# A change to a kernel

A Trainium2 kernel in raw Bass. Each change is traced through the code before it is run; then its result is given, and at the end why.

## The inputs

From the reference program:

~~~python
kernel_name = 'mk_conv_attn_hybrid_d4_conv_nchw128_r4_6cc230'
~~~

The reference program's inputs, by name, type and shape:

~~~text
x: float32 [32, 32, 16, 16]
L0_conv_g: float32 [32]
L0_conv_w_qkv: float32 [384, 32]
L0_conv_mem_kv: float32 [2, 4, 32, 4]
L0_conv_w_out: float32 [32, 128]
L0_conv_b_out: float32 [32]
L1_conv_weight_comp: float32 [32, 169]
L1_conv_kpe: float32 [1, 1, 51, 51]
L2_attn_v_matrix: float32 [4, 8, 1, 32, 32]
L2_attn_q_matrix: float32 [4, 8, 1, 32, 32]
L2_ffn_router_w: float32 [32, 8]
L2_ffn_router_b: float32 [8]
L2_ffn_expert_w: float32 [8, 32, 32]
L2_ffn_expert_b: float32 [8, 32]
L3_attn_Wq: float32 [32, 32]
L3_attn_bq: float32 [32]
L3_attn_Wk: float32 [32, 32]
L3_attn_bk: float32 [32]
L3_attn_Wv: float32 [32, 32]
L3_attn_bv: float32 [32]
L3_attn_Wu: float32 [32, 64]
L3_attn_bu: float32 [64]
L3_attn_pos_w: float32 [1023]
L3_attn_ln_gamma: float32 [64]
L3_attn_ln_beta: float32 [64]
L3_attn_Wf: float32 [64, 32]
L3_attn_bf: float32 [32]
L3_ffn_ffn_w1: float32 [33, 19, 32, 128]
L3_ffn_ffn_b1: float32 [33, 19, 128]
L3_ffn_ffn_w2: float32 [33, 19, 128, 32]
L3_ffn_ffn_b2: float32 [33, 19, 32]
L3_ffn_wq: float32 [33, 19, 32, 32]
L3_ffn_wk: float32 [33, 19, 32, 32]
L3_ffn_wv: float32 [33, 19, 32, 32]
L3_ffn_wo: float32 [33, 19, 32, 32]
L3_ffn_attn_mask: bool [33, 19]
L3_ffn_ffn_mask: bool [33, 19]
~~~

## The kernel

This version passes the check below. Parts that the changes do not touch are left out, as marked.

~~~python
import concourse.bass as bass
import numpy as np
from concourse import mybir
from contextlib import ExitStack
F32 = mybir.dt.float32
BF16 = mybir.dt.bfloat16
I32 = mybir.dt.int32
ALU = mybir.AluOpType
ACT = mybir.ActivationFunctionType
AXX = mybir.AxisListType.X
B, C, H, W = 32, 32, 16, 16
N = H * W
J, G = 4, 8
S = N // 128
COLS = G * N
CH = 512
NCH = COLS // CH
QN = 4
NQ = N // QN
HEADS, DH = 4, 32
MEM = 4
KS, CONV_P = 51, 13
R = H - 1
CLASSES = 9
# ... lines 25 to 27 left out
E = 8
AH, AHD = 4, 8
NB, NOPS, HID = 33, 19, 128
EARLY = 128 + 2 * 23 * W + 384 + C + MEM + 128 + B + 2 + CONV_P ** 2
LASTING = 3 * 128 + AH * 32 + 32 + E + J + E + 2 * C + 9 + 7 * 128 + J * E + NOPS + NB + 1
EPS_GN, EPS_T, EPS_A = 1e-5, 1e-5, 1e-3
class Mem:
    pass
def gather_squares(pe, m, bank, sq, g, first, final):
    for q in range(QN):
# ... lines 38 to 57 stand in the diff
    n = len(parts)
    mean_ready = sem(name + "_mean_ready")
    centred = sem(name + "_centred")
# ... lines 61 to 63 left out
    inverted = sem(name + "_inverted")
    spread = sem(name + "_spread")
    scaled = sem(name + "_scaled")
    shifted = sem(name + "_shifted")
    ps = m.ps
# ... lines 69 to 71 left out
    def run_pe(pe):
# ... lines 73 to 78 left out
        for k in range(NCH):
            pe.wait_ge(squared, n * (k + 1))
            for g in (2 * k, 2 * k + 1):
# ... lines 82 to 88 stand in the diff
            dve.wait_ge(mean_ready, k + 1)
            if ready:
                ready(dve, k)
            for i in range(n):
# ... lines 93 to 100 stand in the diff
    def run_act(act):
        for k in range(NCH):
            for i in range(n):
# ... lines 104 to 106 left out
        act.activation(m.rstd[:, NQ:2 * NQ], ps[:, NCH, 0:NQ], ACT.Sqrt, bias=eps,
# ... lines 108 to 115 left out
    norm = Mem()
    norm.pe, norm.dve, norm.act, norm.done = run_pe, run_dve, run_act, scaled
    norm.shifted = shifted
    return norm
def instance_norm(nc, m, sem, name, src, dst, src_loaded, beside_sp, first_act=None, beside_pool=None, then_act=None):
# ... lines 121 to 124 left out
    done = sem(name + "_done")
    with nc.Block() as block:
        @block.vector
        def _(dve):
# ... lines 129 to 136 left out
            dve.reciprocal(m.inv8[:, :], m.std8[:, :]).then_inc(inv, 1)
            dve.wait_ge(inv, 1)
            for g in range(G):
                c = slice(g * N, (g + 1) * N)
                dve.tensor_scalar(dst[:, c], src[:, c], m.bag[:, 2 * g:2 * g + 1], m.inv8[:, g:g + 1],
                                  ALU.subtract, ALU.mult).then_inc(done, 1)
# ... lines 143 to 157 left out
def linear_attention(nc, m, sem):
    ps = m.ps
# ... lines 160 to 162 left out
    xn = m.tmpA
    squared = sem("la_squared")
    norm2_ready = sem("la_norm2_ready")
# ... lines 166 to 171 stand in the diff
    wvq_made = sem("la_wvq_made")
    classes = sem("la_classes")
    kmax_ready = sem("la_kmax_ready")
# ... lines 175 to 212 left out
    def tile(t, u):
        g, s = divmod(u, S)
        return t[:, :, :].rearrange("p (j g) n -> p j g n", j=J)[:, :, g, s * 128:(s + 1) * 128]
    def by_head(t):
        return t.rearrange("p (j h) -> p j h", j=J)
    with nc.Block() as block:
        @block.tensor
        def _(pe):
            for k in range(NCH):
                pe.wait_ge(squared, k + 1)
# ... lines 223 to 229 stand in the diff
            def project(w):
                p, u = order[w]
                j, g = unit(u)
                rows = slice(32 * j, 32 * j + 32)
                bank_free(pe, w)
                if p == "k":
                    mm = pe.matmul(ps[:, w % 4, :], m.wqkv[rows, 128:256], xn[rows, g * N:(g + 2) * N],
# ... lines 237 to 262 left out
            for w in range(3 * UN + LAG):
# ... lines 264 to 267 left out
                if w == UN + 5:
                    pe.wait_ge(memexp_done, 1)
                    pe.wait_ge(kt_copied, UN)
                    pe.transpose(ps[:, 4, 0:128], m.em[:, :], m.ident[:, :]).then_inc(memt_ready, 1)
# ... lines 272 to 306 left out
        def _(dve):
            own = sem("la_dve")
            dve.tensor_reduce(m.small[:, 0:1], m.memk[:, :], AXX, ALU.max).then_inc(memmax_ready, 1)
            dve.tensor_scalar(m.gs[:, :], m.gcol[:, :], float(C) ** 0.5, None, ALU.mult).then_inc(own, 1)
            dve.wait_ge(own, 1)
            dve.tensor_scalar(m.wqkv[:, :], m.wqkv[:, :], m.gs[:, 0:1], None, ALU.mult).then_inc(w_scaled, 1)
# ... lines 313 to 322 stand in the diff
            for u in range(UN):
                j, g = unit(u)
                b = j * G + g
# ... lines 326 to 332 left out
            dve.tensor_tensor(m.em[:, :].rearrange("p (b m) -> p b m", m=MEM),
                              m.memk[:, None, :].broadcast_to([128, B, MEM]),
                              m.knegmax[:, :, None].broadcast_to([128, B, MEM]), ALU.add).then_inc(memshift_done, 1)
            def normalise(u):
# ... lines 337 to 339 left out
                dve.tensor_reduce(by_head(m.qsum[:, st]), q, AXX, ALU.add).then_inc(qsum_ready, 1)
                dve.wait_ge(qsum_ready, u + 1)
                dve.reciprocal(m.qinv[:, st], m.qsum[:, st]).then_inc(qinv_ready, 1)
# ... lines 343 to 355 left out
            dve.tensor_reduce(m.memsum[:, :], m.em[:, :].rearrange("p (b m) -> p b m", m=MEM), AXX,
                              ALU.add).then_inc(memsum, 1)
            dve.wait_ge(memsum, 1)
            dve.wait_ge(kexp_done, 2 * UN)
            dve.tensor_tensor(m.ksum[:, :], m.ksum[:, :], m.memsum[:, :], ALU.add).then_inc(memsum, 1)
            dve.wait_ge(memsum, 2)
            dve.reciprocal(m.ksum[:, :], m.ksum[:, :]).then_inc(memsum, 1)
# ... lines 363 to 365 left out
            for q in range(B // 4):
                dve.wait_ge(ctx_ready, q + 1)
                dve.tensor_tensor(m.ct[:, 4 * q:4 * q + 4, :], ps[:, q % 4, :].rearrange("p (b d) -> p b d", b=4),
                                  m.blkone[:, None, :].broadcast_to([128, 4, 128]), ALU.mult).then_inc(ctx_copied, 1)
            dve.wait_ge(memsum, 4)
            dve.wait_ge(w2_ready, 1)
            dve.tensor_tensor(m.w2[:, :, :], ps[:, 4:6, :].rearrange("p a (b c) -> p (a b) c", c=C),
                              m.ksum[:, :, None].broadcast_to([128, B, C]), ALU.mult).then_inc(w2_scaled, 1)
            for k in range(NCH):
                c = slice(k * CH, (k + 1) * CH)
                dve.wait_ge(out_ready, k + 1)
                dve.scalar_tensor_tensor(m.x[:, c], ps[:, k, :], m.bout[:, 0:1], m.x[:, c],
                                         ALU.add, ALU.add).then_inc(added, 1)
        @block.scalar
        def _(act):
# ... lines 381 to 384 left out
            act.activation(m.rstd[:, NQ:2 * NQ], ps[:, 4, 0:NQ], ACT.Sqrt).then_inc(norm_ready, 1)
            def copy_transposed(p, u):
                j, g = unit(u)
                b = j * G + g
                if p == 0:
                    act.wait_ge(kt_ready, u + 1)
                    act.activation(ekt[:, b:b + 2, :].rearrange("p b n -> p (b n)"), ps[:, 4 + u % 4, :],
                                   ACT.Copy).then_inc(kt_copied, 1)
                else:
                    act.wait_ge(qt_ready, u + 1)
                    act.activation(tile(qf, u), ps[:, 4 + u % 4, :].rearrange("p (j n) -> p j n", j=J),
                                   ACT.Copy).then_inc(qt_copied, 1)
# ... lines 397 to 408 left out
            for u in range(UN + 4):
                if u < UN:
# ... lines 411 to 413 left out
                    act.activation(tile(vt, u), ps[:, (UN + 2 * u + 1) % 4, :].rearrange("p (j n) -> p j n", j=J),
                                   ACT.Copy).then_inc(v_copied, 1)
                if u == 2:
                    act.wait_ge(memt_ready, 1)
                    act.activation(m.emt[:, :], ps[:, 4, 0:128], ACT.Copy).then_inc(memt_copied, 1)
# ... lines 419 to 421 left out
        def _(sp):
            sp.wait_ge(classes, CLASSES)
            sp.dma_start(m.scratch_w, m.wclass[:, :, :]).then_inc(m.classes_stored, 16)
# ... lines 425 to 432 left out
        def _(pool):
# ... lines 434 to 440 left out
            for q, (lo, hi) in enumerate(CLASS_SPANS):
                n = hi - lo + 1
                pool.tensor_copy(m.wclass[:, :, R - hi:R - lo + 1],
                                 wc[:, CLASS0:CLASS0 + CLASSES, CLASS0 + q:CLASS0 + q + 1]
                                 .broadcast_to([C, CLASSES, n])).then_inc(classes, 1)
            pool.tensor_tensor(m.memv_b[:, :, :], m.memv[:, None, :].broadcast_to([128, B, 128]),
                               m.memmask[:, :, None].broadcast_to([128, B, 128]), ALU.mult).then_inc(memv_masked, 1)
            for u in range(UN):
                q = tile(qt, u).rearrange("p j (h d) -> p j h d", h=HEADS)
                pool.wait_ge(qinv_ready, u + 1)
                pool.tensor_tensor(q, q, by_head(m.qinv[:, 16 * u:16 * u + 16]).unsqueeze(3)
                                   .broadcast_to([128, J, HEADS, DH]), ALU.mult).then_inc(qnorm_done, 1)
def peripheral_convolution(nc, m, sem, d):
    ps = m.ps
    zt = m.tmpA
    T = m.big
# ... lines 457 to 471 left out
    with nc.Block() as block:
# ... lines 473 to 525 left out
        def _(act):
            for q in range(NCH):
                act.wait_ge(yt_ready, q + 1)
                act.activation(zt[:, :].rearrange("p (s g x) -> p g s x", s=S, g=G)[:, 2 * q:2 * q + 2],
                               ps[:, q, :].rearrange("p (g s x) -> p g s x", g=2, s=S),
                               ACT.Copy).then_inc(yt_copied, 1)
            for w in range(0, NT, 2):
                y, s = divmod(w, S)
                act.wait_ge(t_ready, w + 1)
                act.activation(T[:, s, y, :], ps[:, w % 4, :], ACT.Copy).then_inc(t_copied_a, 1)
            for ci in range(C // 4):
                act.wait_ge(out_ready, ci + 1)
                act.activation(m.co[:, ci, :], ps[:, (4 + ci) % 8, 0:N],
                               ACT.Copy).then_inc(out_copied, 1)
        @block.vector
        def _(dve):
            dve.wait_ge(turned, 1)
            dve.tensor_copy(m.kmat[:, :, :].rearrange("p s n -> p (s n)"), ps[:, 4, :]).then_inc(turned_copied, 1)
            for w in range(1, NT, 2):
                y, s = divmod(w, S)
                dve.wait_ge(t_ready, w + 1)
                dve.tensor_copy(T[:, s, y, :], ps[:, w % 4, :]).then_inc(t_copied_v, 1)
# ... lines 548 to 551 left out
            for k in range(NCH):
                c = slice(k * CH, (k + 1) * CH)
                dve.tensor_tensor(m.x[:, c], m.x[:, c], m.tmpB[:, c], ALU.add).then_inc(added, 1)
def linear_transformer(nc, m, sem):
    ps = m.ps
    zt = m.tmpA
    HALVES = range(2)
    GH = G // 2
# ... lines 560 to 562 left out
    zt_copied = sem("lt_zt_copied")
# ... lines 564 to 584 left out
    def bank_rg(hf):
        return ps[:, 5 + 2 * hf, 0:GH * 32]
    def by_batch(t):
        return t.rearrange("p (g d) -> p g d", g=GH)
    def spread(dve, dst, src):
        return dve.tensor_tensor(dst.rearrange("p g (j c) -> p g j c", j=J),
                                 src.unsqueeze(2).broadcast_to([128, GH, J, 32]),
                                 m.blkone[:, :].rearrange("p (j c) -> p j c", j=J).unsqueeze(1)
                                 .broadcast_to([128, GH, J, 32]), ALU.mult)
    norm = token_norm(m, sem, "ln1", [m.x], [m.z], EPS_T, m.blkmean)
    with nc.Block() as block:
        @block.tensor
# ... lines 597 to 610 stand in the diff
                                   zt[:, t * 128:(t + 1) * 128], zt[:, t * 128:(t + 1) * 128],
                                   start=(s == 0), stop=(s == S - 1))
                if g % GH == GH - 1:
                    mm.then_inc(g_ready[g // GH], 1)
            for L in range(LAYERS):
                for hf in HALVES:
                    pe.wait_ge(g_masked[hf], L + 1)
                    for g in range(GH * hf, GH * hf + GH):
# ... lines 619 to 622 left out
                for hf in HALVES:
                    pe.wait_ge(p_copied[hf], GH // 2 * (L + 1))
# ... lines 625 to 661 left out
        def _(dve):
            norm.dve(dve)
            for hf in HALVES:
                dve.wait_ge(g_ready[hf], 1)
                dve.tensor_tensor(half(gbd, hf), by_batch(ps[:, 5 + 2 * hf, :]),
                                  m.blkone[:, None, :].broadcast_to([128, GH, 128]), ALU.mult).then_inc(g_masked[hf], 1)
            for L in range(LAYERS):
                for hf in HALVES:
# ... lines 670 to 672 left out
                    dve.scalar_tensor_tensor(half(m.amat, hf), by_batch(bank_mw(hf)), 1.0 / (N * ZHEADS),
                                             m.ident32[:, None, :].broadcast_to([128, GH, 32]),
                                             ALU.mult, ALU.add).then_inc(a_made[hf], 1)
                    dve.wait_ge(a_made[hf], L + 1)
                    spread(dve, half(abd, hf), half(m.amat, hf)).then_inc(abd_made[hf], 1)
                if L < LAYERS - 1:
                    for hf in HALVES:
                        dve.wait_ge(g_ready[hf], L + 2)
                        spread(dve, half(gbd, hf), by_batch(bank_rg(hf))).then_inc(g_masked[hf], 1)
            for hf in HALVES:
                dve.wait_ge(wt_copied[hf], LAYERS)
                spread(dve, half(abd, hf), half(m.wt, hf)).then_inc(wbd_made[hf], 1)
# ... lines 685 to 687 left out
            for k in range(NCH):
                c = slice(k * CH, (k + 1) * CH)
                dve.wait_ge(out_ready, k + 1)
                dve.tensor_tensor(m.x[:, c], m.x[:, c], ps[:, (2, 3, 4, 6)[k], :], ALU.add).then_inc(added, 1)
        @block.scalar
        def _(act):
# ... lines 694 to 700 stand in the diff
                    act.wait_ge(p_ready[hf], NCH // 2 * L + q % (NCH // 2) + 1)
                    act.activation(m.pmat[:, 2 * q:2 * q + 2, :].rearrange("p g d -> p (g d)"), ps[:, q, :],
                                   ACT.Copy).then_inc(p_copied[hf], 1)
                for hf in HALVES:
                    if L < LAYERS - 1:
                        act.wait_ge(r_ready[hf], L + 1)
                        act.activation(half(m.rmat, hf), by_batch(bank_rg(hf)), ACT.Copy).then_inc(r_copied[hf], 1)
                    act.wait_ge(wt_ready[hf], L + 1)
                    act.activation(half(m.wt, hf), by_batch(bank_mw(hf)), ACT.Copy).then_inc(wt_copied[hf], 1)
def mixture_of_experts(nc, m, sem):
    ps = m.ps
# ... lines 712 to 727 left out
    def lots(t):
        return t.rearrange("p (t e) -> p t e", e=E)
    norm = token_norm(m, sem, "ln2", [m.x], [m.z], EPS_T, m.blkmean)
    with nc.Block() as block:
        @block.tensor
        def _(pe):
# ... lines 734 to 741 stand in the diff
            gt_ps = ps[:, 1:3, :].rearrange("p a n -> p (a n)").bitcast(BF16)
            for t in range(G * S):
                mm = pe.transpose(gt_ps[:, t * 128:(t + 1) * 128], m.gparts[:, t, :, :].rearrange("p a e -> p (a e)"),
# ... lines 745 to 772 left out
        def _(sp):
            sp.wait_ge(norm.done, NCH)
# ... lines 775 to 777 left out
        def add(dve, k):
            c = slice(k * CH, (k + 1) * CH)
            dve.wait_ge(out_ready, 2 * (k + 1))
            dve.tensor_tensor(m.x[:, c], m.x[:, c], ps[:, 6 + k % 2, :], ALU.add).then_inc(added, 1)
        @block.vector
        def _(dve):
            norm.dve(dve)
            n = 0
            def step(ins):
                nonlocal n
                ins.then_inc(steps, 1)
                n += 1
                dve.wait_ge(steps, n)
            l, k, one, sel = (lots(t) for t in (m.lg, m.key, m.one1, m.sel2))
# ... lines 792 to 798 stand in the diff
            step(dve.scalar_tensor_tensor(k, l, 0.0, rank, ALU.is_ge, ALU.mult))
            step(dve.tensor_reduce(st[:, 1, :], k, AXX, ALU.max))
            step(dve.tensor_tensor(one, k, st[:, 1, :].unsqueeze(2).broadcast_to(bc), ALU.is_equal))
            step(dve.scalar_tensor_tensor(k, one, -3.0e38, l, ALU.mult, ALU.add))
            step(dve.tensor_reduce(st[:, 3, :], k, AXX, ALU.max))
            step(dve.tensor_tensor(k, k, st[:, 3, :].unsqueeze(2).broadcast_to(bc), ALU.is_ge))
            step(dve.tensor_tensor(k, k, rank, ALU.mult))
            step(dve.tensor_reduce(st[:, 1, :], k, AXX, ALU.max))
            step(dve.tensor_tensor(sel, k, st[:, 1, :].unsqueeze(2).broadcast_to(bc), ALU.is_equal))
            step(dve.tensor_tensor(sel, sel, one, ALU.add))
# ... lines 809 to 834 left out
        def _(act):
# ... lines 836 to 839 left out
            for h in range(2):
                act.wait_ge(gt_ready, h + 1)
                act.activation(m.gt[:, h * 1024:(h + 1) * 1024], gt_ps[:, h * 1024:(h + 1) * 1024],
                               ACT.Copy).then_inc(gt_copied, 1)
# ... lines 844 to 846 left out
def squared_attention(nc, m, sem):
    ps = m.ps
# ... lines 849 to 851 left out
    exact = [m.tmpB, m.rstd]
# ... lines 853 to 886 left out
    norm = token_norm(m, sem, "ln3", [m.x], [m.z], EPS_T, m.blkmean)
    with nc.Block() as block:
# ... lines 889 to 899 left out
        @block.tensor
        def _(pe):
            norm.pe(pe)
# ... lines 903 to 915 stand in the diff
            pe.wait_ge(silu_done, 2 * NCH)
            pe.wait_ge(v_done, NCH)
# ... lines 918 to 933 left out
            def scores(u):
# ... lines 935 to 941 left out
                for s in range(S):
                    for k in range(2):
                        rows = slice(64 * k, 64 * k + 64)
# ... lines 945 to 948 left out
            def values(u0):
# ... lines 950 to 953 left out
                for k in range(2):
                    for s in range(S):
                        for u in (u0, u0 + 1):
                            g, hp, j = order[u]
                            h = 2 * hp + k
                            at = 0 if s == 0 else N
# ... lines 960 to 978 left out
        def _(dve):
            norm.dve(dve)
            for x in range(2):
                for k in range(NCH):
# ... lines 983 to 985 left out
                    dve.tensor_tensor(exact[x][:, c], exact[x][:, c], m.qkparts[:, x, 0, c],
                                      ALU.subtract).then_inc(split, 1)
                    dve.wait_ge(split, n + 2 * k + 1)
                    dve.tensor_copy(m.qkparts[:, x, 1, c], exact[x][:, c]).then_inc(split, 1)
                for k in range(NCH):
                    c = slice(k * CH, (k + 1) * CH)
                    dve.wait_ge(split, n + 2 * k + 2)
                    dve.tensor_tensor(m.qkparts[:, x, 2, c], exact[x][:, c], m.qkparts[:, x, 1, c],
                                      ALU.subtract).then_inc(split, 1)
                if x == 0:
# ... lines 996 to 1002 stand in the diff
                dve.tensor_copy(m.pa[:, k * CH:(k + 1) * CH], ps[:, 4 + k, :]).then_inc(pos_copied, 1)
            for w in range(0, len(arrangement), 2):
# ... lines 1005 to 1024 left out
        def _(act):
            norm.act(act)
            for x in range(2):
# ... lines 1028 to 1034 stand in the diff
            for k in range(NCH):
                c = slice(k * CH, (k + 1) * CH)
                act.wait_ge(v_biased, k + 1)
                act.activation(vtok[:, c], vtok[:, c], ACT.Silu).then_inc(v_done, 1)
            for w in range(1, len(arrangement), 2):
                act.wait_ge(arranged_ready, w + 1)
                act.activation(arranged_to(w), ps[:, w % 4, :], ACT.Copy).then_inc(arranged[1], 1)
            def silu(u):
# ... lines 1043 to 1045 left out
                act.activation(a, a, ACT.Silu, scale=1.0 / AHD).then_inc(act_done, 1)
# ... lines 1047 to 1069 left out
    norm = token_norm(m, sem, "sa_norm", [m.sa, m.pa], [m.sa, m.pa], EPS_A, m.blkmean64, gamma)
# ... lines 1071 to 1075 left out
    both = ((1, m.pa), (0, m.sa))
    last_norm = token_norm(m, sem, "ln4", [m.x], [m.h], EPS_T, m.blkmean,
                           ready=lambda eng, k: eng.wait_ge(summed, NCH + k + 1))
    with nc.Block() as block:
# ... lines 1080 to 1089 stand in the diff
                for i, part in enumerate((m.sa, m.pa)):
                    mm = pe.matmul(ps[:, k, :], m.wfbd[:, i, :], part[:, k * CH:(k + 1) * CH],
                                   start=(i == 0), stop=(i == 1))
# ... lines 1093 to 1095 left out
        def _(dve):
            norm.dve(dve)
            for w, (i, part) in enumerate(both):
                for k in range(NCH):
# ... lines 1100 to 1106 stand in the diff
                dve.tensor_tensor(m.x[:, c], m.x[:, c], z[:, c], ALU.add).then_inc(summed, 1)
            for k in range(NCH):
# ... lines 1109 to 1111 left out
                dve.tensor_tensor(m.x[:, c], m.x[:, c], m.tmpB[:, c], ALU.add).then_inc(summed, 1)
            last_norm.dve(dve)
        @block.scalar
        def _(act):
            norm.act(act)
# ... lines 1117 to 1121 left out
def routed_blocks(nc, m, sem):
    ps = m.ps
# ... lines 1124 to 1134 left out
    loaded = sem("rb_loaded")
# ... lines 1136 to 1171 left out
    with nc.Block() as block:
        @block.sync
        def _(sp):
            regs = registers(sp, "sp")
            state(sp, go["sp"], regs)
            with sp.While(lambda: sp.snap(regs[0]) < NB):
                at = sp.snap(regs[0], min_val=0, max_val=NB - 1) * NOPS + sp.snap(regs[1], min_val=0, max_val=NOPS - 1)
                at = sp.snap(at, min_val=0, max_val=NB * NOPS - 1)
                def row(t):
                    return t[bass.ds(at, 1)]
                sp.dma_start(m.w1[:, :], row(m.d_w1).broadcast_to([J, C, HID])).then_inc(up_loaded, 16)
                sp.dma_start(m.wsm[:, :, :].rearrange("d k (j c) -> d k j c", j=J),
                             row(m.d_small)[0].rearrange("d (k c) -> d k c", k=4)[:, :, None, :]
                             .broadcast_to([C, 4, J, C])).then_inc(matrices, 16)
                sp.dma_start(m.w2f[:, :], row(m.d_w2)[0]).then_inc(loaded, 16)
                sp.dma_start(m.b1[:, :], row(m.d_b1)[0]).then_inc(loaded, 16)
                sp.dma_start(m.b2[:, :], row(m.d_b2).broadcast_to([J, C, 1])).then_inc(loaded, 16)
                state(sp, go["sp"], regs)
        @block.tensor
        def _(pe):
            regs = registers(pe, "pe")
            def probe():
                pe.wait_ge(settled, 1)
                pe.transpose(ps[0:1, 0, 0:C], h[0:C, 0:1], m.ident[0:C, 0:C]).then_inc(probed, 1)
                pe.sem_clear(settled)
            def attention():
# ... lines 1198 to 1211 left out
                def scores(u):
# ... lines 1213 to 1219 left out
                    for s in range(S):
                        for i in range(2):
                            rows = slice(32 * (2 * jp + i), 32 * (2 * jp + i) + 32)
# ... lines 1223 to 1226 left out
                def transposes(u):
# ... lines 1228 to 1233 left out
                    for i in range(2):
                        for s in range(S):
                            for ms in range(S):
                                at = (2 * i + s) * N + ms * 128
# ... lines 1238 to 1240 left out
                def values(u):
# ... lines 1242 to 1246 left out
                    for part in range(2):
                        for s in range(S):
                            t = 2 * g + s
                            for i in range(2):
                                j = 2 * jp + i
                                rows = slice(32 * j, 32 * j + 32)
# ... lines 1253 to 1271 left out
            def feed_forward():
                pe.wait_ge(up_loaded, 16)
                def up(w):
                    k, j = divmod(w, J)
                    rows = slice(32 * j, 32 * j + 32)
# ... lines 1277 to 1282 left out
                for k in range(NCH):
                    for w in range(J * (k + 1), min(J * (k + 2), J * NCH)):
                        up(w)
                    if k == 0:
                        pe.wait_ge(loaded, 16 * NLOAD)
# ... lines 1288 to 1310 left out
        def _(act):
            regs = registers(act, "act")
            def clear(loads=False):
# ... lines 1314 to 1316 left out
                if loads:
                    act.wait_ge(matrices, 16)
                    act.wait_ge(up_loaded, 16)
                    act.wait_ge(loaded, 16 * NLOAD)
# ... lines 1321 to 1323 left out
            def attention():
                for k in range(NCH):
                    act.wait_ge(u_ready, k + 1)
                    act.activation(ut[:, k * CH:(k + 1) * CH], ps[:, 4 + k, :], ACT.Copy).then_inc(u_copied, 1)
                def copy_transposed(u):
# ... lines 1329 to 1331 left out
                    act.activation(m.ext[:, u % 2, 0:2 * N], ps[:, 4, :], ACT.Copy).then_inc(t_copied_a, 1)
# ... lines 1333 to 1347 left out
                for k in range(NCH):
                    act.wait_ge(y_ready, k + 1)
                    act.activation(h[:, k * CH:(k + 1) * CH], ps[:, k, :], ACT.Copy).then_inc(y_copied, 1)
# ... lines 1351 to 1355 left out
            def feed_forward():
                act.wait_ge(loaded, 16 * NLOAD)
# ... lines 1358 to 1382 left out
        def _(dve):
            regs = registers(dve, "dve")
            def choose():
                n = 0
                def step(ins):
                    nonlocal n
                    ins.then_inc(ctl, 1)
                    n += 1
                    dve.wait_ge(ctl, n)
# ... lines 1392 to 1407 left out
                dve.tensor_reduce(sc[:, 3:4], m.cand[:, :], AXX, ALU.add).then_inc(ctl, 1)
                dve.tensor_scalar(m.lim[:, :], sc[:, 2:3], -1.0, None, ALU.add).then_inc(ctl, 1)
                dve.tensor_scalar(m.state[:, 0:1], sc[:, 2:3], -1.0, float(TOP), ALU.mult, ALU.add).then_inc(ctl, 1)
                dve.tensor_scalar(m.state[:, 1:2], sc[:, 1:2], -1.0, float(TOP), ALU.mult, ALU.add).then_inc(ctl, 1)
# ... lines 1412 to 1419 left out
            def attention():
# ... lines 1421 to 1432 left out
                def normalise(g):
                    dve.wait_ge(pv_ready, 2 * (g + 1))
                    dve.reciprocal(m.rd[:, g % 2, :], ps[:, 6 + g % 2, N:2 * N]).then_inc(inv_done, 1)
# ... lines 1436 to 1452 left out
            def feed_forward():
                dve.wait_ge(loaded, 16 * NLOAD)
# ... lines 1455 to 1476 left out
    with nc.Block() as block:
        @block.vector
        def _(dve):
            for k in range(NCH):
                c = slice(k * CH, (k + 1) * CH)
                dve.tensor_tensor(m.x[:, c], m.x[:, c], h[:, c], ALU.add).then_inc(added, 1)
# ... lines 1483 to 1490 left out
def place(nc, m, ctx):
    def sb(name, shape, dt=F32):
        return ctx.enter_context(nc.sbuf_tensor(name, shape, dt))
    m.ps = ctx.enter_context(nc.psum_tensor("ps", [128, 8, CH], F32))
    R_ = sb("R", [128, 4 * B * N])
    P_ = sb("P", [128, 2 * COLS])
    Q_ = sb("Q", [128, 2 * COLS])
# ... lines 1498 to 1500 left out
    m.tmpB, m.rstd = Q_[:, 0:COLS], Q_[:, COLS:2 * COLS]
    def view(at, names, dims, dt=F32, base=R_):
        size = 1
        for d in dims:
            size *= d
        t = base[:, at:at + (size // 2 if dt == BF16 else size)]
        if dt != F32:
            t = t.bitcast(dt)
        if len(dims) == 1:
            return t
        letters = "abcde"[:len(dims)]
        kw = {letters[i]: dims[i] for i in range(1, len(dims))}
        return t.rearrange(f"p ({' '.join(letters)}) -> p {' '.join(letters)}", **kw)
# ... lines 1514 to 1520 left out
    at = 2 * r
# ... lines 1522 to 1530 left out
    at = 3 * r + COLS + 1024
# ... lines 1532 to 1534 left out
    at = 0
# ... lines 1536 to 1558 left out
    def packed(t, dims_of):
        out, at = [], 0
        for dims in dims_of:
            out.append(view(at, "", dims, base=t))
            at += int(np.prod(dims))
        assert at == t.shape[1]
        return out
    m.early = sb("early", [128, EARLY])
# ... lines 1567 to 1569 left out
    m.lasting = sb("lasting", [128, LASTING])
    (m.ident, m.blkone, m.causal, m.headmask, m.ident32, m.rank, m.jmask, m.rb, m.ebrep, m.bv, m.gam,
     m.bet, m.bu, m.bf, m.bqk, m.wqkbd, m.wvbd, m.rwbd, m.wubd, m.wfbd, revop, revstep) = packed(
        m.lasting, [[128], [128], [128], [AH, 32], [32], [E], [J], [E], [C], [C], [2], [2], [2], [1], [2],
# ... lines 1574 to 1580 stand in the diff
    m.sele32 = view(3 * r + 7168, "", [E, 128])
    m.ones32 = sb("ones32", [128, 32])
    m.eps = sb("eps", [128, 2])
    m.gs = sb("gs", [128, 1])
    m.small = sb("small", [128, 4])
    m.bst = sb("bst", [128, 6 * G])
    m.bag = sb("bag", [128, 2 * G])
    m.std8 = sb("std8", [128, G])
    m.inv8 = sb("inv8", [128, G])
    m.kmax = sb("kmax", [128, B])
    m.knegmax = sb("knegmax", [128, B])
    m.ksum = sb("ksum", [128, B])
    m.memsum = sb("memsum", [128, B])
    m.em = m.blkmean
    m.emt = m.blkmean64
    m.qmax, m.qsum, m.qinv = (m.z[:, i * 256:(i + 1) * 256] for i in range(3))
    m.w2 = view(0, "", [B, C], base=P_)
    m.wclass = view(COLS + 512, "", [CLASSES, 2 * R + 1], base=Q_)[0:C]
    m.bl = view(3 * r, "", [C, W])
    m.br = view(3 * r + CH, "", [C, W])
    m.bparts = (view(0, "", [3, CH], BF16, base=P_), view(3 * r + 3200, "", [3, CH], BF16))
    m.onehot = (view(3 * r + 3200 + 768, "", [23 * W], BF16), view(3 * r + 3200 + 768 + 192, "", [23 * W], BF16))
    m.kmat = view(2 * CH, "", [S, N], base=P_)
    m.ebpart = sb("ebpart", [128, 3, C], BF16)
    m.ebbd = sb("ebbd", [128, 3, 128], BF16)
    m.relt = sb("relt", [128, S, N])
    m.kmat_rev = m.relt
    m.wsm = view(COLS + 12 * N + 6 * CH + 2 * N + 1280, "", [4, 128])[0:C]
    m.w1 = view(0, "", [HID], base=m.early)
    m.w2f = view(128, "", [C], base=m.early)
    m.b1 = sb("b1", [128, 1])
    m.b2 = sb("b2", [128, 1])
# ... lines 1613 to 1632 left out
def load_first(nc, m, sem, d):
    x_loaded = [sem(f"ld_x_loaded_{k}") for k in range(NCH)]
    set_up = sem("ld_set_up")
    def start_sp(sp):
# ... lines 1637 to 1640 left out
        for s in range(S):
            for y in range(H // S):
                first = KS // 2 - R
                src = toeplitz_rows(d.kpe, (first + y + (S - 1 - s) * (H // S)) * KS + first, 1,
                                    (W, [[KS, H], [1, W]]))
                sp.dma_start(m.kmat_rev[16 * y:16 * y + 16, s, :].rearrange("p (y x) -> p y x", y=H),
                             src).then_inc(m.loaded_kpe, 16)
# ... lines 1648 to 1654 stand in the diff
    def set_values(pool):
        pool.memset(m.eps[:, 0:1], EPS_GN).then_inc(set_up, 1)
        pool.memset(m.eps[:, 1:2], EPS_A).then_inc(set_up, 1)
# ... lines 1658 to 1660 left out
def load_second(nc, m, sem, d):
    def start(sp):
        sp.dma_start(m.qv[:, :], d.qv).then_inc(m.loaded, 16)
        sp.dma_start(m.ew4[:, :, :], d.ew4).then_inc(m.loaded, 16)
        sp.dma_start(m.sele32[:, :, :], d.sele).then_inc(m.loaded, 16)
        sp.dma_start(m.masks[:, :, :], d.masks).then_inc(m.loaded, 16)
# ... lines 1667 to 1670 left out
    def first_parts(act):
        for s, t in enumerate((m.ol, m.orr)):
            act.activation(m.onehot[s][:, :], t[:, :], ACT.Copy).then_inc(cast, 1)
        act.wait_ge(m.loaded_classes, 16 * 16)
        for s in range(2):
            act.activation(m.bparts[s][:, 0, :], rest[s], ACT.Copy).then_inc(cast, 1)
    def second_parts(act):
        for s in range(2):
            act.wait_ge(left, s + 1)
            act.activation(m.bparts[s][:, 1, :], rest[s], ACT.Copy).then_inc(cast, 1)
# ... lines 1681 to 1689 left out
def prepare(dve, m, made):
    n = 0
    def step(ins):
        nonlocal n
        ins.then_inc(made, 1)
        n += 1
        dve.wait_ge(made, n)
    dve.wait_ge(m.loaded, 16 * 8)
# ... lines 1698 to 1715 left out
def conv_attn_hybrid(nc, d):
    m = Mem()
    with ExitStack() as ctx:
        def stages(*runs, last=False):
            sems = []
            with ExitStack() as own:
                def sem(name):
                    sems.append(own.enter_context(nc.semaphore(name)))
                    return sems[-1]
# ... lines 1725 to 1750 left out
        m.loaded = ctx.enter_context(nc.semaphore("loaded"))
# ... lines 1752 to 1758 left out
def constants():
# ... lines 1760 to 1762 left out
    out = {"ident": np.eye(128, dtype=f),
# ... lines 1764 to 1767 left out
           "ident32": (p[:, None] % 32 == np.arange(32)[None, :]).astype(f),
           "rank": np.broadcast_to(np.arange(E, 0, -1), (128, E)).astype(f),
           "revop": (64 - np.arange(NOPS))[None, :].astype(f),
           "revstep": (64 - np.arange(NB + 1))[None, :].astype(f)}
    part, j, e = p // 32, p // E % J, p % E
    live = part < 3
    out["jmask"] = (live[:, None] & (j[:, None] == np.arange(J))).astype(f)
    q = np.arange(2 * J)
    out["sele"] = (live[:, None, None] & (j[:, None, None] == q[None, :, None] // 2)
                   & (e[:, None, None] == 4 * (q[None, :, None] % 2) + p // C)).astype(f)
# ... lines 1778 to 1784 stand in the diff
    sel = np.zeros((3, AH, AHD, 2, 2, 2, 8, AHD), f)
    for x in range(2):
        for h in range(AH):
            for term, part_of in enumerate(terms[x]):
                sel[part_of, h, :, x, h // 2, h % 2, term, :] = np.eye(AHD)
    out["selqk"] = sel.reshape(96, 512)
    for name, first, lo in (("ol", 0, -R), ("orr", 1, -R + 8)):
        t = np.zeros((8, 16, 23, 16), f)
# ... lines 1793 to 1798 left out
def kernel(**inputs):
# ... lines 1800 to 1804 left out
    def tile(t):
        return np.tile(t, (J, 1))
# ... lines 1807 to 1811 left out
    def rows(t, n=128):
# ... lines 1813 to 1818 left out
    early = [c["exchange"], c["ol"], c["orr"], tile(a["L0_conv_w_qkv"].T), a["L0_conv_w_out"].T,
             a["L0_conv_mem_kv"][0].reshape(HEADS * DH, MEM),
             np.tile(a["L0_conv_mem_kv"][1].transpose(2, 0, 1).reshape(MEM, HEADS * DH), (B, 1)), c["memmask"],
             tile(a["L0_conv_g"].reshape(C, 1)), tile(a["L0_conv_b_out"].reshape(C, 1)),
             below(a["L1_conv_weight_comp"])]
    lasting = [c["ident"], c["blkone"], c["causal"], c["headmask"].reshape(128, -1), c["ident32"], c["rank"],
               c["jmask"], rows(a["L2_ffn_router_b"]), np.tile(eb, (128 // E, 1)), rows(a["L3_attn_bv"]),
# ... lines 1826 to 1860 left out
~~~

## The check

Each version is built for the chip and then run in the instruction-level simulator with its race detector on. The run must end, and the outputs must be finite and agree with the reference within bounds. A version can fail by a data race, a semaphore race, a deadlock, NaN or inf, wrong values, a read of memory that it has not written, or a refusal by the build. The simulator fills memory that was never written with NaN and refuses most reads of bytes that still belong to an earlier tile.

## Change 1, to the kernel above

~~~diff
--- before.py
+++ after.py
@@ -38,20 +38,18 @@
         mm = pe.matmul(m.ps[32 * q:32 * q + 32, bank, 0:NQ], m.gather[:, g, :],
                        sq[:, g * N + q * NQ:g * N + (q + 1) * NQ], start=first, stop=final)
     return mm
-SPREAD_SETS = ((0, 0, G // 2), (4, G // 2, G))
-BANKS_FREE = NCH // 2
 def spread_rows(pe, m, spread):
-    for bank, g0, g1 in SPREAD_SETS:
-        for g in range(g0, g1):
-            for q in range(QN):
-                mm = pe.matmul(m.ps[:, bank + q, (g - g0) * NQ:(g - g0 + 1) * NQ],
-                               m.scatter[32 * q:32 * q + 32, g, :], m.rstd[32 * q:32 * q + 32, 0:NQ],
-                               start=True, stop=True)
-        mm.then_inc(spread, 1)
+    for q in range(QN):
+        mm = pe.matmul(m.ps[:, q, :], m.scatter[32 * q:32 * q + 32, 0:128], m.rows[32 * q:32 * q + 32, :],
+                       start=True, stop=True)
+    mm.then_inc(spread, 1)
+def expand_rows(dve, m, inverted):
+    dve.wait_ge(inverted, 1)
+    return dve.tensor_tensor(m.rows[:, :].rearrange("p (g n) -> p g n", g=G),
+                             m.rstd[:, None, 0:NQ].broadcast_to([128, G, NQ]),
+                             m.scatter[:, 128:128 + G].unsqueeze(2).broadcast_to([128, G, NQ]), ALU.mult)
 def spread_chunk(m, k):
-    bank, g0, g1 = SPREAD_SETS[k // BANKS_FREE]
-    at = (2 * k - g0) * NQ
-    return m.ps[:, bank:bank + QN, at:at + 2 * NQ].rearrange("p q (g n) -> p g q n", g=2)
+    return m.ps[:, 0:QN, 2 * k * NQ:2 * (k + 1) * NQ].rearrange("p q (g n) -> p g q n", g=2)
 def by_quarter(t):
     return t.rearrange("p (g q n) -> p g q n", g=2, q=QN)
 def token_norm(m, sem, name, parts, outs, eps, mean_w, gamma=None, ready=None):
@@ -82,7 +80,7 @@
                 for i in range(n):
                     mm = gather_squares(pe, m, NCH, sq[i], g, g == 0 and i == 0, g == G - 1 and i == n - 1)
         mm.then_inc(var_ready, 1)
-        pe.wait_ge(inverted, 1)
+        pe.wait_ge(inverted, 2)
         spread_rows(pe, m, spread)
     def run_dve(dve):
         for k in range(NCH):
@@ -93,8 +91,9 @@
                 dve.tensor_tensor(ch(outs[i], k), ch(parts[i], k), ps[:, k, :], ALU.subtract).then_inc(centred, 1)
         dve.wait_ge(std_ready, 1)
         dve.reciprocal(m.rstd[:, 0:NQ], m.rstd[:, NQ:2 * NQ]).then_inc(inverted, 1)
+        expand_rows(dve, m, inverted).then_inc(inverted, 1)
         for k in range(NCH):
-            dve.wait_ge(spread, k // BANKS_FREE + 1)
+            dve.wait_ge(spread, 1)
             for i in range(n):
                 o = by_quarter(ch(outs[i], k))
                 dve.tensor_tensor(o, o, spread_chunk(m, k), ALU.mult).then_inc(scaled, 1)
@@ -166,6 +165,7 @@
     norm_ready = sem("la_norm_ready")
     inv_ready = sem("la_inv_ready")
     spread = sem("la_spread")
+    expanded = sem("la_expanded")
     w_scaled = sem("la_w_scaled")
     xn_ready = sem("la_xn_ready")
     proj_ready = sem("la_proj_ready")
@@ -223,7 +223,7 @@
                 for g in (2 * k, 2 * k + 1):
                     mm = gather_squares(pe, m, 4, m.tmpB, g, g == 0, g == G - 1)
             mm.then_inc(norm2_ready, 1)
-            pe.wait_ge(inv_ready, 2)
+            pe.wait_ge(expanded, 2)
             spread_rows(pe, m, spread)
             pe.wait_ge(w_scaled, 1)
             pe.wait_ge(xn_ready, NCH)
@@ -313,10 +313,11 @@
             dve.wait_ge(norm_ready, 1)
             dve.tensor_scalar(m.rstd[:, NQ:2 * NQ], m.rstd[:, NQ:2 * NQ], 1e-12, None, ALU.max).then_inc(inv_ready, 1)
             dve.wait_ge(inv_ready, 1)
-            dve.reciprocal(m.rstd[:, 0:NQ], m.rstd[:, NQ:2 * NQ]).then_inc(inv_ready, 1)
+            dve.reciprocal(m.rstd[:, 0:NQ], m.rstd[:, NQ:2 * NQ]).then_inc(expanded, 1)
+            expand_rows(dve, m, expanded).then_inc(expanded, 1)
             for k in range(NCH):
                 c = slice(k * CH, (k + 1) * CH)
-                dve.wait_ge(spread, k // BANKS_FREE + 1)
+                dve.wait_ge(spread, 1)
                 dve.tensor_tensor(by_quarter(xn[:, c]), by_quarter(m.z[:, c]), spread_chunk(m, k),
                                   ALU.mult).then_inc(xn_ready, 1)
             dve.wait_ge(memmax_ready, 1)
@@ -597,14 +598,14 @@
         def _(pe):
             norm.pe(pe)
             for q in range(NCH):
-                pe.wait_ge(norm.done, max(q + 1, BANKS_FREE))
+                pe.wait_ge(norm.done, q + 1)
                 for i in range(4):
                     t = 4 * q + i
-                    mm = pe.transpose(ps[:, q, i * 128:(i + 1) * 128], m.z[:, t * 128:(t + 1) * 128], m.ident[:, :])
+                    mm = pe.transpose(ps[:, 4 + q, i * 128:(i + 1) * 128], m.z[:, t * 128:(t + 1) * 128], m.ident[:, :])
                 mm.then_inc(zt_ready, 1)
             for g in range(G):
                 if g % 2 == 0:
-                    pe.wait_ge(zt_copied, g // 2 + 1)
+                    pe.wait_ge(zt_copied, max(g // 2 + 1, 2))
                 for s in range(S):
                     t = 2 * g + s
                     mm = pe.matmul(ps[:, 5 + 2 * (g // GH), (g % GH) * 128:(g % GH) * 128 + 128],
@@ -694,7 +695,7 @@
             norm.act(act)
             for q in range(NCH):
                 act.wait_ge(zt_ready, q + 1)
-                act.activation(zt[:, q * CH:(q + 1) * CH], ps[:, q, :], ACT.Copy).then_inc(zt_copied, 1)
+                act.activation(zt[:, q * CH:(q + 1) * CH], ps[:, 4 + q, :], ACT.Copy).then_inc(zt_copied, 1)
             for L in range(LAYERS):
                 for q in range(NCH):
                     hf = q // (NCH // 2)
@@ -734,8 +735,8 @@
             norm.pe(pe)
             for t in range(G * S):
                 if t % 4 == 0:
-                    pe.wait_ge(norm.done, max(t // 4 + 1, BANKS_FREE))
-                mm = pe.matmul(ps[:, 0, t * 32:(t + 1) * 32], z[:, t * 128:(t + 1) * 128], m.rwbd[:, :],
+                    pe.wait_ge(norm.done, t // 4 + 1)
+                mm = pe.matmul(ps[:, 5, t * 32:(t + 1) * 32], z[:, t * 128:(t + 1) * 128], m.rwbd[:, :],
                                start=True, stop=True)
             mm.then_inc(logits_ready, 1)
             pe.wait_ge(parts_made, 4)
@@ -792,7 +793,7 @@
             bc = [128, NT, E]
             st = m.stat
             dve.wait_ge(logits_ready, 1)
-            step(dve.tensor_tensor(l, lots(ps[:, 0, :]), m.rb[:, None, :].broadcast_to(bc), ALU.add))
+            step(dve.tensor_tensor(l, lots(ps[:, 5, :]), m.rb[:, None, :].broadcast_to(bc), ALU.add))
             step(dve.tensor_reduce(st[:, 0, :], l, AXX, ALU.max))
             rank = m.rank[:, None, :].broadcast_to(bc)
             step(dve.tensor_tensor(l, l, st[:, 0, :].unsqueeze(2).broadcast_to(bc), ALU.subtract))
@@ -903,13 +904,15 @@
             for x in range(2):
                 for k in range(NCH):
                     if x == 0:
-                        pe.wait_ge(norm.done, max(k + 1, BANKS_FREE))
-                    pe.matmul(ps[:, NCH * x + k, :], m.wqkbd[:, x, :], z[:, k * CH:(k + 1) * CH],
+                        pe.wait_ge(norm.done, k + 1)
+                    elif k == 0:
+                        pe.wait_ge(norm.done, NCH)
+                    pe.matmul(ps[:, NCH * (1 - x) + k, :], m.wqkbd[:, x, :], z[:, k * CH:(k + 1) * CH],
                               start=True, stop=True).then_inc(projected, 1)
             for t in range(G * S):
                 if t % 4 == 0:
                     pe.wait_ge(silu_done, t // 4 + 1)
-                mm = pe.matmul(ps[:, t // 4, (t % 4) * 128:(t % 4) * 128 + 128], z[:, t * 128:(t + 1) * 128],
+                mm = pe.matmul(ps[:, 4 + t // 4, (t % 4) * 128:(t % 4) * 128 + 128], z[:, t * 128:(t + 1) * 128],
                                m.wvbd[:, :], start=True, stop=True)
                 if t % 4 == 3:
                     mm.then_inc(v_ready, 1)
@@ -996,7 +999,7 @@
                     for k in range(NCH):
                         dve.wait_ge(v_ready, k + 1)
                         dve.tensor_tensor(vtok[:, k * CH:(k + 1) * CH].rearrange("p (a d) -> p a d", d=32),
-                                          ps[:, k, :].rearrange("p (a d) -> p a d", d=32),
+                                          ps[:, 4 + k, :].rearrange("p (a d) -> p a d", d=32),
                                           m.bv[:, None, :].broadcast_to([128, 16, 32]), ALU.add).then_inc(v_biased, 1)
             for k in range(NCH):
                 dve.wait_ge(pos_ready, k + 1)
@@ -1028,7 +1031,7 @@
                 for k in range(NCH):
                     c = slice(k * CH, (k + 1) * CH)
                     act.wait_ge(projected, NCH * x + k + 1)
-                    act.activation(exact[x][:, c], ps[:, NCH * x + k, :], ACT.Silu,
+                    act.activation(exact[x][:, c], ps[:, NCH * (1 - x) + k, :], ACT.Silu,
                                    bias=m.bqk[:, x:x + 1]).then_inc(silu_done, 1)
                     act.wait_ge(silu_done, NCH * x + k + 1)
                     act.activation(m.qkparts[:, x, 0, c], exact[x][:, c], ACT.Copy).then_inc(cast_done, 1)
@@ -1080,10 +1083,11 @@
         @block.tensor
         def _(pe):
             norm.pe(pe)
-            for w, (i, _) in enumerate(both):
-                pe.wait_ge(norm.done, 2 * BANKS_FREE if w == 0 else 2 * NCH)
+            for i, _ in both:
                 for k in range(NCH):
-                    pe.matmul(ps[:, 4 * w + k, :], m.wubd[:, i, :], z[:, k * CH:(k + 1) * CH],
+                    if i == 0:
+                        pe.wait_ge(norm.done, 2 * NCH)
+                    pe.matmul(ps[:, 4 * i + k, :], m.wubd[:, i, :], z[:, k * CH:(k + 1) * CH],
                               start=True, stop=True).then_inc(u_ready, 1)
             for k in range(NCH):
                 pe.wait_ge(gated, NCH + k + 1)
@@ -1100,7 +1104,7 @@
                     c = slice(k * CH, (k + 1) * CH)
                     dve.wait_ge(norm.shifted, 2 * k + i + 1)
                     dve.wait_ge(u_ready, NCH * w + k + 1)
-                    dve.scalar_tensor_tensor(part[:, c], ps[:, 4 * w + k, :], m.bu[:, i:i + 1], part[:, c],
+                    dve.scalar_tensor_tensor(part[:, c], ps[:, 4 * i + k, :], m.bu[:, i:i + 1], part[:, c],
                                              ALU.add, ALU.mult).then_inc(gated, 1)
             for k in range(NCH):
                 c = slice(k * CH, (k + 1) * CH)
@@ -1574,7 +1578,8 @@
                     [2, 128], [128], [J * E], [2, 128], [2, 128], [NOPS], [NB + 1]])
     m.revop, m.revstep = revop[0:1], revstep[0:1]
     m.gather = sb("gather", [128, G, B])
-    m.scatter = sb("scatter", [128, G, 128])
+    m.scatter = sb("scatter", [128, 128 + G])
+    m.rows = m.rstd[:, 2 * NQ:2 * NQ + CH]
     m.identb = sb("identb", [128, 128], BF16)
     m.blkmean = sb("blkmean", [128, 128])
     m.blkmean64 = sb("blkmean64", [128, 128])
@@ -1648,7 +1653,7 @@
         sp.wait_ge(m.loaded, 16 * 4)
     def start_act(act):
         act.dma_start(m.gather[:, :, :], d.gather).then_inc(m.loaded, 16)
-        act.dma_start(m.scatter[:, :, :], d.scatter).then_inc(m.loaded, 16)
+        act.dma_start(m.scatter[:, :], d.scatter).then_inc(m.loaded, 16)
         act.dma_start(m.early[:, :], d.early).then_inc(m.loaded, 16)
         act.dma_start(m.lasting[:, :], d.lasting).then_inc(m.loaded, 16)
         act.wait_ge(set_up, 4)
@@ -1778,7 +1783,7 @@
     b = np.arange(B)
     own = (p[:, None] // C == b[None, :] % J)[:, None, :] & (b[None, None, :] // J == np.arange(G)[None, :, None])
     out["gather"] = own.astype(f)
-    out["scatter"] = np.tile(own.transpose(2, 1, 0), (QN, 1, 1)).astype(f)
+    out["scatter"] = np.tile(np.concatenate([own.any(axis=1).T, own.any(axis=0).T], axis=1), (QN, 1)).astype(f)
     out["headmask"] = np.broadcast_to(np.arange(32)[None, :] // AHD == np.arange(AH)[:, None],
                                       (128, AH, 32)).astype(f)
     terms = ((0, 0, 0, 1, 1, 2), (0, 1, 2, 0, 1, 0))
~~~

### Trace

**Step 1. The hunks in order.**
- `spread_rows`: two sets on banks 0-3 and 4-7 become one set of four matmuls on banks 0-3. `expand_rows` (new, DVE) writes `m.rows`. `spread_chunk` reads only banks 0-3.
- `token_norm` PE: waits `inverted` 2 instead of 1. DVE: adds the expand step and waits `spread` 1.
- `linear_attention`: new semaphore `la_expanded`; PE waits it at 2; DVE increments it twice.
- `linear_transformer`: transposes move from banks q to banks 4+q, with the act copies; the `zt_copied` wait becomes `max(g // 2 + 1, 2)`.
- `mixture_of_experts`: logits move from bank 0 to bank 5.
- `squared_attention`: x=0 goes to banks 4-7, x=1 to banks 0-3, V to banks 4-7.
- The block after `sa_norm`: banks become `4 * i + k`, with the wait on 2*NCH for i=0 only.
- `place`: `scatter` becomes [128, 136], and `m.rows` is a view of `m.rstd`. The DMA and the constant follow.

**Step 2. Is the new constant right?** `own` has shape [128, G, B]. `own.any(axis=1).T` is [32, 128], true where b%4 equals p//32. `own.any(axis=0).T` is [32, 8], true where b//4 equals g. Concatenated they give [32, 136], tiled four times to [128, 136], which matches `sb("scatter", [128, 128 + G])`. Row 32q+b of `rows` holds rstd[32q+b, n] only in block g=b//4. The matmul sums over b with b%4 = p//32 and so selects b = 4g + p//32. The algebra holds.

**Step 3. Are the spread matmuls legal and ordered?** K is 32 at rows 32q, and the output is 512 fp32, one whole bank per q. Each row tile has its own bank, so the PSUM warning about two row tiles in one bank is not met. The increment sits on the last matmul, and the Trainium skill's TensorE page states that matmuls start and complete in program order, so `spread` 1 covers all four. This closes.

**Step 4. Semaphores of the norm.** DVE: reciprocal gives `inverted` 1, `expand_rows` waits 1, then increments to 2; PE waits 2. In linear attention `expanded` goes 1, 2 in the same way, while `inv_ready` now reaches only 1, and DVE waits it at 1. PE no longer waits `inv_ready` 2 in the printed lines. No wait is left short here.

**Step 5. Which bytes does `m.rows` take?** `m.rstd` is Q_ from COLS, and rows is `m.rstd[:, 2 * NQ:2 * NQ + CH]`, which is rstd 128 to 640, or Q_ COLS+128 to COLS+640. Now `m.wclass = view(COLS + 512, "", [CLASSES, 2 * R + 1], base=Q_)[0:C]` covers 9*31 = 279 columns, Q_ COLS+512 to COLS+791, on partitions 0-31. The overlap is Q_ COLS+512 to COLS+640 on 32 partitions, i.e. groups 6 and 7 of rows. Before the change only rstd 0 to 128 was used by the spread, which is clear of it.

In linear attention Pool writes `m.wclass[:, :, R - hi:R - lo + 1]` with `classes`, and SP then stores it after `sp.wait_ge(classes, CLASSES)`. DVE writes rows in the same block, and PE reads them. Does anything order the two? The printed DVE lines wait `norm_ready`, `inv_ready` and `expanded`, none of which is `classes`. In the other direction, Pool's first waits are in lines 434 to 440, left out, so an order from PE's spread to Pool cannot be excluded. A strong suspicion, not certain from the printed lines.

**Step 6. Linear transformer, first trips.** PE, q=0: waits `norm.done` 1 and transposes into bank 4. Bank 4 held the variance, which act's Sqrt read before `std_ready`, on which the reciprocal waits; it is free. q=1, 2, 3 go to banks 5, 6, 7, while DVE reads banks 0-3 for scaling. These are disjoint.

Then the Gram loop writes `ps[:, 5 + 2 * (g // GH), ...]` with GH=4. For g=0..3 the bank is 5, which held transposes q=1. At g=0 the wait is max(1, 2) = 2, so the act copy of bank 5 is done. This half closes.

**Step 7. Linear transformer, g=4.** The bank is 5 + 2*1 = 7. Which data stands there? Transposes q=3, put in `ps[:, 4 + q, ...]` = bank 7. Act reads them by `act.activation(zt[:, q * CH:(q + 1) * CH], ps[:, 4 + q, :], ACT.Copy).then_inc(zt_copied, 1)`, which raises `zt_copied` to 4 at its end.

The PE wait at g=4 is `pe.wait_ge(zt_copied, max(g // 2 + 1, 2))` = max(3, 2) = 3. Three means that copies q=0, 1, 2 are done. The next act instruction, the copy of bank 7, may be running or not begun. PE's g=4 matmul, reading zt tiles t=8 and 9 of chunk q=2, goes ahead and overwrites bank 7 columns 0 to 127 with `start=(s == 0)`.

Could another wait order it? Between the wait at g=0 (2), g=2 (2) and g=4 (3) the printed loop has none, and g=6, which waits 4, comes after g=4 and g=5. In the old code the transposes were in banks 0-3, so no transpose stood in bank 7. A read by act of bank 7 and a PE write of bank 7 are unordered. The PSUM page names TensorE-write with ScalarE-read on one bank and quadrant as a collision. This is a data race on every schedule, since no edge exists.

**Step 8. Mixture of experts.** Logits in bank 5 need `norm.done` t//4+1; bank 5 is not in the spread. DVE adds from bank 5 after `logits_ready`. The transposed gates in banks 1-2 wait `parts_made` 4, which by the data flow follows the logits on the DVE queue, itself after the scaling. Later users of bank 5 are left out.

**Step 9. Squared attention.** x=0, k=0 goes to bank 4 after `norm.done` 1. x=1 goes to banks 0-3 after NCH, when DVE has finished with them. V at t=0 goes to bank 4 and waits `silu_done` 1, the act read of bank 4; t=12 waits 4 and takes bank 7. `exact[1]` is all of `m.rstd`, over rows; act's x=1 writes wait `projected`, which PE raises after its spread reads and after `norm.done` NCH. Ordered.

**Step 10. After `sa_norm`.** i=1 goes to banks 4-7 with no wait on `norm.done`. PE has passed `inverted` 2, so the variance in bank 4 has been read. i=0 goes to banks 0-3 after 2*NCH. DVE reads `4 * i + k` to match.

**Step 11. Weighing.** Step 7 is an unordered pair fully visible in printed lines. Step 5 is a likely second one, in an earlier stage, and of the same class. Operands are legal, counts do not deadlock, and values are right but for the races. The race detector is expected to report first an unordered access, in linear attention if Pool's hidden waits do not order it, otherwise on bank 7 at g=4.

Verdict before the run: it fails with a data race (chance of passing: 4 in 100).

### Result

The version failed with a data race.

~~~text
RaceCondition: Single-core race (core 0)
WRITE(Q) without proper synchronization with prior op WRITE(Q) which is Pool instruction #12, but this WRITE is only synchronized with Pool instructions through #8.
Prior Instruction I-1119 :  PL TensorCopy out=[dt.float32@Q_set+2583:[[4096, 32], [31, 9], [1, 8]]] in=[dt.float32@early_set+1474:[[1615, 32], [13, 9], [0, 8]]]  update:S[la_classes]++1
Current Instruction I-663 : DVE TensorTensor wait:S[la_expanded]>=1 out=[dt.float32@Q_set+2176:[[4096, 128], [1, 512]]] in=[dt.float32@Q_set+2048:[[4096, 128], [0, 8], [1, 64]], dt.float32@scatter_set+128:[[136, 128], [1, 8], [0, 64]]] op=AluOpType.mult  update:S[la_expanded]++1
~~~

## Trying a fix

Step 5 found it: DVE I-663 writes `m.rows` at Q 2176-2687; Pool #12 (I-1119) writes `m.wclass` from 2583, while DVE is synchronized only through #8. `m.rows` needs storage of its own. Step 7's bank 7 fault needs `zt_copied` 4 at g=4 and is mended too.

~~~diff
--- before.py
+++ after.py
@@ -606,5 +606,5 @@
             for g in range(G):
                 if g % 2 == 0:
-                    pe.wait_ge(zt_copied, max(g // 2 + 1, 2))
+                    pe.wait_ge(zt_copied, 2 if g < GH else NCH)
                 for s in range(S):
                     t = 2 * g + s
@@ -1580,5 +1580,5 @@
     m.gather = sb("gather", [128, G, B])
     m.scatter = sb("scatter", [128, 128 + G])
-    m.rows = m.rstd[:, 2 * NQ:2 * NQ + CH]
+    m.rows = sb("norm_rows", [128, CH])
     m.identb = sb("identb", [128, 128], BF16)
     m.blkmean = sb("blkmean", [128, 128])
~~~

A separate tensor removes the overlap with `m.wclass` whatever Pool's timing. The space holds: `scatter` shrank from 1024 to 136 columns, so 136 + 512 = 648 stays below the old total. The wait values 2, 2, 4, 4 cover both zt chunks and the reads of banks 5 and 7, and four copies reach 4 without waiting on the Gram products. The remaining risk is a moved bank meeting a user in left-out lines, likely in the expert stage. Chance of passing: 86 in 100.

The patched version passed the check.

The pass confirms that separate storage for `m.rows` ends the reported overlap; the patched version was not run on a chip. The patch cures the fault and adds no wait for it. It gives up the sharing of `m.rstd` and takes 512 more columns than the failing version. The `zt_copied` hunk closes step 7's missing order by the printed lines, but no run tested it alone.

## Why change 1 failed

The rule is that two engines may not touch the same bytes without an order between them when at least one of them writes; here both write. It comes from the message and from the Trainium skill's architecture page, which calls unsynced concurrent access a real hazard. Before the change the printed lines of the norm in linear attention used only the first 128 columns of `m.rstd`, clear of `m.wclass`. A chip could be harmed (not run): either write can land last, and the store to `m.scratch_w` waits on `classes`, not on DVE.

The trace in hindsight. Step 5 decided it: both column ranges and the missing `classes` wait were right. It was held open because Pool's first waits stood in left-out lines; the result settles that they do not order this pair. Its "only rstd 0 to 128 was used by the spread" is false: `spread_rows` read `0:NQ`, columns 0 to 64, and 64 to 128 held the square roots; the conclusion stands.

Step 7, ranked as an unordered pair fully visible in printed lines, is a second fault, not shown by this message. The patched version does not have it, since its wait at g=4 is `NCH`, which is 4.

To carry over. When a change gives a buffer a larger view inside a shared region, list every other view of that region with start and end in columns, and for each overlap find the waits or drains, with the program order around them, that put each write before or after every read and write of those bytes, by another engine or by the same one. When transposes move to other banks, recount the wait before each later matmul that reuses such a bank.
